# A change to a kernel

A Trainium2 kernel in raw Bass. Each change is traced through the code before it is run; then its result is given, and at the end why.

## The inputs

From the reference program:

~~~python
kernel_name = 'mk_seq_postln_d1_jaxref_r8_49c361'
_drawn_inputs = setup_inputs
def setup_inputs(seed: int=0):
    np.random.seed(seed)
    _w = jnp.asarray
    def _L0_attn_setup():
        import jax, jax.numpy as jnp
        import numpy as np
        N_HEAD = 16
        N_EMBED = 256
        N_BLOCK = 256
        THETA = 10000.0
        def _rope_cos_sin(n_head, head_dim):
            freqs = THETA ** (-(jnp.arange(0, head_dim, 2, dtype=jnp.float32) / head_dim))
            t = jnp.arange(n_head, dtype=jnp.float32)
            ang = jnp.outer(t, freqs)
            return (jnp.cos(ang)[None, :, None, :], jnp.sin(ang)[None, :, None, :])
        def _apply_rope(x, cos, sin):
            B, H, T, hd = x.shape
            xp = x.reshape(B, H, T, hd // 2, 2)
            a, b = (xp[..., 0], xp[..., 1])
            out = jnp.stack([a * cos - b * sin, a * sin + b * cos], axis=-1)
            return out.reshape(B, H, T, hd)
        key = jax.random.key(seed)
        ks = jax.random.split(key, 5)
        E = N_EMBED
        x = jax.random.normal(ks[0], (2, 256, E), dtype=jnp.float32)
        s = 1.0 / np.sqrt(E)
        w_attn = jax.random.normal(ks[1], (E, 3 * E), dtype=jnp.float32) * s
        b_attn = jnp.zeros((3 * E,), dtype=jnp.float32)
        w_proj = jax.random.normal(ks[2], (E, E), dtype=jnp.float32) * s
        b_proj = jnp.zeros((E,), dtype=jnp.float32)
        return {'x': x, 'w_attn': w_attn, 'b_attn': b_attn, 'w_proj': w_proj, 'b_proj': b_proj}
    _L0_attn_in = _L0_attn_setup()
    def _L0_ffn_setup():
        import jax, jax.numpy as jnp
        import numpy as np
        D_MODEL = 256
        FFN = 512
        N_EXPERTS = 8
        TOP_K = 2
        key = jax.random.key(seed)
        k1, k2, k3, k4 = jax.random.split(key, 4)
        scale = 0.02
        hidden_states = jax.random.normal(k1, (4, 128, D_MODEL), dtype=jnp.float32)
        router_w = jax.random.normal(k2, (N_EXPERTS, D_MODEL), dtype=jnp.float32) * scale
        ws = jax.random.normal(k3, (N_EXPERTS, 2 * FFN, D_MODEL), dtype=jnp.float32) * scale
        w2s = jax.random.normal(k4, (N_EXPERTS, D_MODEL, FFN), dtype=jnp.float32) * scale
        return {'hidden_states': hidden_states, 'router_w': router_w, 'ws': ws, 'w2s': w2s}
    _L0_ffn_in = _L0_ffn_setup()
    _d = {'L0_attn_x': _L0_attn_in['x'], 'L0_attn_w_attn': _L0_attn_in['w_attn'], 'L0_attn_b_attn': _L0_attn_in['b_attn'], 'L0_attn_w_proj': _L0_attn_in['w_proj'], 'L0_attn_b_proj': _L0_attn_in['b_proj'], 'L0_ffn_router_w': _L0_ffn_in['router_w'], 'L0_ffn_ws': _L0_ffn_in['ws'], 'L0_ffn_w2s': _L0_ffn_in['w2s']}
    _x0 = _d['L0_attn_x']
    _d['L0_attn_x'] = jax.random.normal(jax.random.fold_in(jax.random.key(seed), 1), (4, 512, 256), dtype=_x0.dtype)
    del _x0
    return _d
def setup_inputs(seed=0):
    import zlib
    import numpy as np
    out = dict(_drawn_inputs(seed))
    spreads = {'L0_attn_b_attn': (0.0, 0.751), 'L0_attn_b_proj': (0.0, 0.1)}
    factors = {'L0_ffn_router_w': 3.812, 'L0_ffn_ws': 3.319, 'L0_ffn_w2s': 3.322}
    for name, (base, spread) in spreads.items():
        noise = np.random.default_rng([zlib.crc32(name.encode()), seed]).standard_normal(out[name].shape)
        drawn = base * np.exp(spread * noise) if base else spread * noise
        out[name] = jnp.asarray(drawn.astype(out[name].dtype))
    for name, factor in factors.items():
        out[name] = (out[name] * factor).astype(out[name].dtype)
    return out
~~~

## The kernel

This version passes the check below. Parts that the changes do not touch are left out, as marked.

~~~python
import concourse.bass as bass
from concourse import mybir
from contextlib import ExitStack
import numpy as np
F32 = mybir.dt.float32
BF16 = mybir.dt.bfloat16
F16 = mybir.dt.float16
I32 = mybir.dt.int32
U32 = mybir.dt.uint32
ALU = mybir.AluOpType
ACT = mybir.ActivationFunctionType
AX = mybir.AxisListType
P = 128
B, T, E = 4, 512, 256
H, HD = 16, 16
NTOK = B * T
NTT = NTOK // P
TT = T // P
KC = E // P
NG = 4
GH = H // NG
NU = B * NG
PARTS = 3
QPART = [0, 0, 0, 1, 2, 1]
KPART = [0, 1, 2, 0, 0, 1]
QRUNS = ((0, 0, 1), (1, 0, 1), (2, 0, 3), (5, 1, 1))
KRUNS = ((0, 0, 3), (3, 0, 1), (4, 0, 2))
SK = HD * len(QPART)
SKM = SK + PARTS * GH
NX, FF, TOPK = 8, 512, 2
REGION = NTOK
# ... lines 32 to 40 stand in the diff
XSCALE = 2.0 ** 11
WSCALE = 2.0 ** 15
# ... lines 43 to 48 stand in the diff
        self.n = 0
    def step(self):
        self.n += 1
        return self.n
def block_kernel(nc, x, xT, w_attn, b_attn, w_proj, b_proj, router_wT, w1T, w2T, cos_sin, cf, cb, kones, tokid, unused, out):
    ctx = ExitStack()
    with ctx:
        def sb(name, shape, dt=F32):
            return ctx.enter_context(nc.sbuf_tensor(name, shape, dt))
        def sem(name):
            return ctx.enter_context(nc.semaphore(name))
# ... lines 60 to 62 left out
        x1_dram = dram("x1_rows", (NTOK + P, 2 * E), F16)
        acc_dram = dram("sum_rows", (NTOK + P, E), F32)
        tok_dram = dram("slot_token", (NSLOT, 2), I32)
        W1 = sb("W1", [P, SPARE + NUNIT * UNIT])
        w1h = W1[:, :].bitcast(F16)
        W2 = sb("W2", [P, 4 * NX * E])
        CF = sb("CF", [P, cf.shape[1]])
        ident = CF[:, 0:P]
        iota8, ebase8 = CF[:, 128:136], CF[:, 136:144]
        thr16, tri8, jidx = CF[:, 144:160], CF[:, 160:224], CF[:, 224:224 + NTAB]
        CB = sb("CB", [P, 8 * P], BF16)
        identb, maskT, tri, onesb = (CB[:, n * P:(n + 1) * P] for n in range(4))
# ... lines 75 to 82 left out
        ONESF = sb("ONESF", [P, P])
        SQ = sb("SQ", [P, KC * NX])
        WLO = sb("WLO", [P, UNIT])
        F2 = [sb(f"F2{n}", [P, 1]) for n in range(2)]
        ROOT = [sb(f"ROOT{n}", [P, 1]) for n in range(2)]
        HALF = sb("HALF", [P, 1])
        SW = sb("SW", [P, 1])
        CW = sb("CW", [P, 1])
        TOK = sb("TOK", [P, NTT], I32)
        TAB = sb("TAB", [1, 2, NTAB], I32)
        K = [sb(f"K{g}", [P, GH, T], BF16) for g in range(NG)]
# ... lines 94 to 101 left out
        NP = [sb(f"NP{p}", [P, TT, PARTS * GH], BF16) for p in range(2)]
# ... lines 103 to 108 left out
        XT1 = sb("XT1", [P, TT, KC, P])
# ... lines 110 to 115 left out
        MRUN = sb("MRUN", [P, NX], BF16)
# ... lines 117 to 143 left out
        NF = sb("NF", [P, NX])
        GE = sb("GE", [P, NX, 16])
        NT = sb("NT", [P, NX])
        CT = sb("CT", [P, NX])
        FT = sb("FT", [P, NX])
        TAKEN = sb("TAKEN", [P, NX])
# ... lines 150 to 156 stand in the diff
        PS = ctx.enter_context(nc.psum_tensor("PS", [P, 8, 512], F32))
        bank = [PS[:, n, :] for n in range(8)]
        Sb = [bank[0], bank[1]]
        STb = [PS[:, 2 + 2 * n:4 + 2 * n, :] for n in range(2)]
        Ob = bank[6]
        MISC = bank[7]
        Ot = MISC.rearrange("p (i h d) -> p i h d", i=TT, h=GH)
        maxb = Ob.bitcast(BF16)
        s_zero, s_wv, s_bqk, s_bv = sem("s_zero"), sem("s_wv"), sem("s_bqk"), sem("s_bv")
        s_wqk = [sem(f"s_wqk{k}") for k in range(KC)]
        s_const, s_rope, s_x = sem("s_const"), sem("s_rope"), [sem(f"s_x{b}") for b in range(B)]
        s_sync = {n: sem("a_" + n) for n in ("init", "one", "dve", "wr", "bias", "bc", "ps", "vps", "qf", "h", "r", "m", "l", "v", "rb")}
        a = s_sync
# ... lines 170 to 176 stand in the diff
        s_xb, s_x1w, s_w, s_sc = sem("s_xb"), sem("s_x1w"), sem("s_w"), sem("s_sc")
        f = {n: sem("c_" + n) for n in ("xt", "xgt", "g", "u", "sil", "h", "th", "ht", "yp", "ys")}
        s_idx, s_g = ([sem(f"s_{n}{q}") for q in range(TRIO)] for n in ("idx", "xg"))
# ... lines 180 to 185 stand in the diff
        V_AFTER = ((0, 1), (2, 3), (4, 5), (6, 7))
        def rope_views(k):
            pair = WA[:, k, 0:2 * E].rearrange("p (q f two) -> p two q f", two=2, q=2)
            turned = WR[:, k, 0:2 * E].rearrange("p (w two f h) -> p two w h f", two=2, f=HD // 2, h=GH)
# ... lines 190 to 194 left out
        def _(sp):
            def load_x(b):
                sp.dma_start(XTB[b], xT[:, b * T:(b + 1) * T].rearrange("(k p) t -> p k t", p=P)).then_inc(s_x[b], 16)
            sp.dma_start(RT, cos_sin.partition_broadcast(P)).then_inc(s_rope, 16)
            for k in range(KC):
                sp.dma_start(WA[:, k, 0:2 * E], w_attn[k * P:(k + 1) * P, 0:2 * E]).then_inc(s_wqk[k], 16)
# ... lines 201 to 214 left out
        def _(act):
# ... lines 216 to 228 left out
            for b in range(B):
                for c in range(4):
# ... lines 231 to 233 left out
                    act.activation(QF[c], bank[c], ACT.Identity, bias=BC[:, c:c + 1]).then_inc(a["qf"], 1)
# ... lines 235 to 242 left out
        def _(dve):
            t = Tally()
            def link(ins):
                ins.then_inc(a["dve"], 1)
                dve.wait_ge(a["dve"], t.step())
            dve.memset(AO[:, 0, :], 0.0).then_inc(a["init"], 1)
# ... lines 249 to 254 stand in the diff
            for p in range(2):
                dve.memset(VA[p][:, :, :, :], float(E) ** 0.5)
            dve.wait_ge(s_rope, 16)
            for k in range(KC):
# ... lines 259 to 268 left out
                dve.tensor_tensor(rodd, heads(tmp[2]), heads(tmp[3]), ALU.add).then_inc(a["wr"], 1)
# ... lines 270 to 334 left out
        def settle(eng, which, value):
            if not isinstance(value, int):
                value = eng.to_reg(value)
                eng.wait_ge(which, 1)
            eng.wait_ge(which, value)
# ... lines 340 to 346 left out
        OUT_AT = {(2, 7): 0, (3, 1): 1}
        POST_AT = {(2, 8): 0, (3, 2): 1}
# ... lines 349 to 363 stand in the diff
            if not isinstance(b, int):
                return True
            return 0 <= b * NG + k - lag < NU
        TB = bank[5:7]
# ... lines 368 to 376 left out
        def _(sp):
            def load_unit(b, g):
                u = b * NG + g
                after(early(b, g, NG), (sp, s["ST"], (u - NG) * NTG + NTG))
                for which, dst, runs in ((1, K[g], KRUNS), (0, Q[g], QRUNS)):
                    for r, part, count in runs:
                        sp.dma_start(dst[r * HD:(r + count) * HD, :, :].rearrange("p h t -> p (h t)"),
                                     qk_dram[which, b, g, part:part + count, :, :, :].rearrange("r d h t -> (r d) (h t)")).then_inc(s_kq[g], 16)
            def load_w1(n):
                at = n * 4 * UNIT
                sp.dma_start(W1[:, SPARE + at:SPARE + at + 4 * UNIT], w1T[:, at:at + 4 * UNIT]).then_inc(s_w1, 16)
            for b in range(B):
                for c in range(4):
                    sp.wait_ge(a["l"], 4 * b + c + 1)
                    for n in range(2):
                        sp.dma_start(qk_dram[c // 2, b, (c % 2) * 2 + n, :, :, :, :].rearrange("r d h t -> (d h) r t"),
                                     PB[c][n * GH * HD:(n + 1) * GH * HD, :, :]).then_inc(s_pb[c], 16)
                if b == 0:
                    for c in range(4):
                        sp.wait_ge(s_pb[c], 32)
                load_unit(0, b)
            for c in range(4):
# ... lines 399 to 417 stand in the diff
            def link(ins):
                ins.then_inc(s["pool"], 1)
                settle(pool, s["pool"], t.step())
# ... lines 421 to 428 left out
            def maxima(b, g):
# ... lines 430 to 432 left out
                part = [NP[p][:, :, r * GH:(r + 1) * GH] for r in range(PARTS)]
# ... lines 434 to 443 left out
                pool.tensor_tensor(RS[:, two, :], VE[:, two, :], MHALF[:, :].unsqueeze(1).broadcast_to([P, 2, 1]), ALU.pow).then_inc(s["rs"], 1)
# ... lines 445 to 449 left out
            def x1_low(b):
                pool.wait_ge(s["x1"], b * 2 + 2)
                pool.wait_ge(s["xh"], b + 1)
                pool.tensor_tensor(X1S[:, :, 1, :], X1[:, :, :], X1S[:, :, 0, :], ALU.subtract).then_inc(s["xl"], 1)
            def residual(b):
                after(early(b, 0, 1), (pool, s_x1w, b * 32))
                settle(pool, s_xb, b * 16 + 16)
                pool.tensor_tensor(XB[:, :, :], XB[:, :, :], BP[:, :].unsqueeze(1).broadcast_to([P, TT, E]), ALU.add).then_inc(s["xb"], 1)
            def pairs(r):
                settle(pool, s_sc, r * (16 * TT * TOPK) + 16)
# ... lines 460 to 470 stand in the diff
                                            PAIR[:, n, k, :], None).then_inc(s_sc, 16)
            def scales():
                pool.wait_ge(s["f2"], 1)
                pool.tensor_tensor(ROOT[0][:, :], F2[1][:, :], MHALF[:, :], ALU.pow)
                pool.tensor_tensor(ROOT[1][:, :], F2[1][:, :], HALF[:, :], ALU.pow).then_inc(s["root"], 1)
                pool.wait_ge(s["root"], 1)
                pool.tensor_scalar(SW[:, :], ROOT[0][:, :], WSCALE, None, ALU.mult).then_inc(s["sc"], 1)
                pool.tensor_scalar(CW[:, :], ROOT[1][:, :], 1.0 / (WSCALE * XSCALE), None, ALU.mult).then_inc(s["sc"], 1)
                pool.wait_ge(s["sc"], 2)
            def weights_low(u):
                pool.wait_ge(s["hi"], u + 1)
# ... lines 482 to 534 stand in the diff
                if j:
# ... lines 536 to 542 stand in the diff
                gather(j)
            for h in range(2):
# ... lines 545 to 560 stand in the diff
            def exps(b, k, n):
                v = b * NG + k - 2
# ... lines 563 to 568 left out
            def ao_columns(b, h, src):
                act.wait_ge(s["at"], b * 2 + h + 1)
                act.activation(XT1[:, 2 * h:2 * h + 2, :, :].rearrange("p n k t -> p (n k t)"), src, ACT.Copy).then_inc(s["atc"], 1)
            def x1_columns(b, h, src):
                act.wait_ge(s["tp"], b * 2 + h + 1)
                act.activation(XT1[:, 2 * h:2 * h + 2, :, :].rearrange("p n k t -> p (n k t)"), src, ACT.Copy, scale=1.0 / XSCALE).then_inc(s["xt"], 1)
            def gate_exp(b):
                act.wait_ge(s["dl"], b + 1)
                act.activation(EX[:, :], DL[:, :], ACT.Exp).then_inc(s["ex"], 1)
            def max_rows(b, k):
                u, g = b * NG + k, (k - 1) % NG
# ... lines 580 to 600 stand in the diff
                act.wait_ge(s["x1"], b * 2 + 2)
                act.activation(X1S[:, :, 0, :], X1[:, :, :], ACT.Copy).then_inc(s["xh"], 1)
            def store_x1(b):
                act.wait_ge(s["xl"], b + 1)
                act.dma_start(x1_dram[bass.ds(b * T, T), :].rearrange("(n p) f -> p n f", p=P), X1S[:, :, :, :].rearrange("p n r f -> p n (r f)")).then_inc(s_x1w, 16)
                act.dma_start(acc_dram[bass.ds(b * T, T), :].rearrange("(n p) f -> p n f", p=P), X1[:, :, :]).then_inc(s_x1w, 16)
            def step(b, k, tails=True, routing=True):
                for n in range(NSG):
# ... lines 609 to 612 left out
                    if n == MAXT_AT and live(b, k, 1):
# ... lines 614 to 621 stand in the diff
                        store_x1(b - 2)
                        act.dma_start(XB[:, :, :], x[(b - 1) * T:b * T, :].rearrange("(n p) f -> p n f", p=P)).then_inc(s_xb, 16)
                    if tails and (k, n) in AT_AT:
                        ao_columns(b - 1, AT_AT[k, n], MISC)
# ... lines 626 to 632 left out
            for k in range(NG):
                step(1, k, routing=False)
            for b in range(2, B):
                for k in range(NG):
                    step(b, k)
# ... lines 638 to 647 stand in the diff
            def silu(j):
                act.wait_ge(f["g"], j + 1)
                act.activation(SIL, G, ACT.Silu, scale=CW[:, :]).then_inc(f["sil"], 1)
            def result(j):
                act.wait_ge(f["yp"], j + 1)
                act.wait_ge(s_idx[j % TRIO], nth(j))
                if j >= TRIO:
                    act.wait_ge(s_acc, (j - TRIO + 1) * 16)
                act.activation(YS[j % TRIO], YP[:, 0:E], ACT.Copy, scale=IDXA[:, j, 1:2].bitcast(F32)).then_inc(f["ys"], 1)
            columns(0)
            for j in range(NTILES):
                if j + 1 < NTILES:
                    columns(j + 1)
# ... lines 661 to 674 stand in the diff
            t = Tally()
            def link(ins):
                ins.then_inc(s["dve"], 1)
                settle(dve, s["dve"], t.step())
            def reduces(b, k, n):
# ... lines 680 to 687 left out
                last.then_inc(s["Sf"], 1)
# ... lines 689 to 714 left out
            def route(r, part):
# ... lines 716 to 731 left out
                    done["float"] = mark(dve.tensor_copy(MIF[:, :, :], MIX[:, :, :]))
# ... lines 733 to 751 left out
                    done["sum"] = mark(dve.tensor_scalar(SM[:, :], EX[:, :], 1.0, 1.0 / XSCALE, ALU.add, ALU.mult))
# ... lines 753 to 760 left out
                elif part == 9:
                    settle(dve, s["dve"], done["slot"])
                    dve.tensor_copy(SLI[:, :, :], SLF[:, :, :]).then_inc(s["slots"], 1)
                    settle(dve, s["dve"], done["first"])
                    dve.tensor_tensor(PAIRF[:, :, 1, 1], PAIRF[:, :, 0, 1], EX[:, :], ALU.mult).then_inc(s["wts"], 1)
                    done["count"] = mark(dve.tensor_reduce(MSUM[:, :], MC[:, :, :].rearrange("p n e -> p e n"), AX.X, ALU.add))
# ... lines 767 to 827 stand in the diff
            def step(b, k, tails=True, routing=True):
                for n in range(NSG):
# ... lines 830 to 833 left out
                    if tails and (k, n) in POST_AT:
                        post(b - 1, POST_AT[k, n], MISC)
                    if routing and not last_steps(b) and (k, n) in ROUTE_AT:
                        route(b - 2, ROUTE_AT[k, n])
# ... lines 838 to 867 stand in the diff
                if j:
                    dve.wait_ge(f["th"], j)
                dve.scalar_tensor_tensor(HH, U, CW[:, :], SIL, ALU.mult, ALU.mult).then_inc(f["h"], 1)
                dve.wait_ge(f["th"], j + 1)
# ... lines 872 to 890 stand in the diff
            def S(b, k, n):
                u, p = b * NG + k, k
                if n == 0:
                    pe.wait_ge(s_kq[k], (b + 1) * (16 * (len(QRUNS) + len(KRUNS))))
# ... lines 895 to 904 left out
            def ST(b, k, n):
# ... lines 906 to 909 left out
                for h in range(GH):
                    for j in range(TT):
                        gr, bk, at = where(h, j)
# ... lines 913 to 918 left out
            def PV(b, k, n, lag=2):
# ... lines 920 to 927 left out
                for j in ((0,), (1, 3), (2,))[n]:
                    for h in range(GH):
                        gr, bk, at = where(h, j)
# ... lines 931 to 988 left out
            def step(b, k, tails=True, routing=True):
# ... lines 990 to 998 left out
                for n in range(NSG):
# ... lines 1000 to 1023 left out
                        x1_T(r, h, reader)
                        reader = (s["xt"], r * 2 + h + 1)
# ... lines 1026 to 1032 stand in the diff
            pe.wait_ge(a["qf"], 4 * B)
            pe.wait_ge(a["v"], 8)
# ... lines 1035 to 1048 stand in the diff
            r = B - 1
            for h in range(2):
                ao_T(r, h, (s["nrm"], NU), TB[h])
# ... lines 1052 to 1055 left out
            def rows_T(j):
                pe.wait_ge(s_g[j % TRIO], nth(j))
# ... lines 1058 to 1062 left out
            def half(j, e, dst, n, done):
                for k in range(KC):
                    for x_part, w_part in ((0, 0), (0, 1), (1, 0)):
                        at = (e + k * NX) * (4 * UNIT) + (2 * n + w_part) * UNIT
# ... lines 1067 to 1084 left out
            def down(j, e):
# ... lines 1086 to 1088 left out
                for k in range(FF // P):
                    last = mm(YP[:, 0:E], HT[:, k, :], W2[:, bass.ds((e + k * NX) * E, E)], start=(k == 0), stop=(k == FF // P - 1))
                last.then_inc(f["yp"], 1)
            pe.wait_ge(s["tab"], 1)
# ... lines 1093 to 1104 stand in the diff
                    rows_T(j + 1)
                up(j, e)
# ... lines 1107 to 1119 stand in the diff
                hidden_T(j)
                e_before = e
            down(NTILES - 1, e_before)
        @block.sync
        def _(sp):
            def fetch(j):
                if j >= TRIO:
                    sp.wait_ge(s_idx[j % TRIO], nth(j) - 16)
# ... lines 1128 to 1139 stand in the diff
        NCHUNK = NTT // CTILES
        s_in, s_out = [sem(f"s_in{c}") for c in range(NCHUNK)], sem("s_out")
        YB = [PT[c // 2][:, c % 2 * CTILES * E:(c % 2 + 1) * CTILES * E].rearrange("p (n f) -> p n f", n=CTILES) for c in range(NCHUNK)]
# ... lines 1143 to 1147 left out
        def _(sp):
            sp.wait_ge(s_acc, 16 * NTILES)
            for q in range(TRIO):
                sp.wait_ge(s_g[q], 16 * (NTILES // TRIO))
            for c in range(NCHUNK):
                sp.dma_start(YB[c], acc_dram[0:NTOK, :].rearrange("(p n) f -> p n f", p=P)[:, c * CTILES:(c + 1) * CTILES, :]).then_inc(s_in[c], 16)
# ... lines 1154 to 1162 left out
                pool.tensor_tensor(RSA[:, row, :], VEA[:, row, :], MHALF[:, :].unsqueeze(1).broadcast_to([P, CTILES, 1]), ALU.pow).then_inc(d["rs"], 1)
# ... lines 1164 to 1238 left out
~~~

## The check

Each version is built for the chip and then run in the instruction-level simulator with its race detector on. The run must end, and the outputs must be finite and agree with the reference within bounds. A version can fail by a data race, a semaphore race, a deadlock, NaN or inf, wrong values, a read of memory that it has not written, or a refusal by the build. The simulator fills memory that was never written with NaN and refuses most reads of bytes that still belong to an earlier tile.

## Change 1, to the kernel above

~~~diff
--- before.py
+++ after.py
@@ -32,9 +32,7 @@
 NTILES = NTOK * TOPK // P + NX - 1
 TRIO = 3
 NTAB = NTILES + TRIO
-NEARLY = ((B - 1) * T * TOPK - NX * (P - 1) + P - 1) // P
-NLATE = NTILES - NEARLY
-NPOOL = 5
+LISTS = [0] + [(n * T * TOPK - NX * (P - 1) + P - 1) // P for n in (B - 2, B - 1)] + [NTILES]
 NSLOT = NX * REGION + NTAB * P
 EPS = 1e-5
 LOW = -3e38
@@ -43,6 +41,8 @@
 UNIT = FF
 NUNIT = KC * NX * 2
 SPARE = 2 * UNIT
+POOL_UNITS = (0, 2, 4, 6, 8, 10, 12, 15, 18, 20)
+DVE_UNITS = tuple(u for u in range(NUNIT) if u not in POOL_UNITS)
 NSG, NTG = 10, 5
 class Tally:
     def __init__(self):
@@ -150,7 +150,7 @@
         STEPS = sb("STEPS", [P, NX])
         LEFT = sb("LEFT", [P, NX])
         G8 = sb("G8", [P, NX, NX])
-        GJ, GP = (XT1[0:1, :, :, :].rearrange("p n k t -> p (n k t)")[:, n * NTAB * NX:(n + 1) * NTAB * NX].rearrange("p (j e) -> p j e", e=NX) for n in range(2))
+        GJ, GP = (K[1][0:1, :, :].rearrange("p h t -> p (h t)").bitcast(F32)[:, n * NTAB * NX:(n + 1) * NTAB * NX].rearrange("p (j e) -> p j e", e=NX) for n in range(2))
         EJ = sb("EJ", [1, NTAB])
         PJ = sb("PJ", [1, NTAB])
         RJ = sb("RJ", [1, NTAB])
@@ -170,7 +170,7 @@
         s_pb = [sem(f"s_pb{c}") for c in range(4)]
         names = ("S", "Sf", "np", "pool", "qm", "ST", "exp", "pv", "va", "ocp", "ot", "rc", "nrm",
                  "mt", "at", "atc", "ap", "res", "x1", "xb", "tp", "xt", "lgp", "lg", "mc", "rkp", "rk", "mrun", "dve", "dl", "ex", "slots",
-                 "cnt", "var", "rs", "wts", "tab", "xh", "xl", "sq", "sqp", "f2", "root", "sc", "hi", "lo", "lop")
+                 "cnt", "nf", "var", "rs", "wts", "tab", "xh", "xl", "sq", "sqp", "f2", "root", "sc", "hi", "lo", "lop")
         s = {n: sem("b_" + n) for n in names}
         s_kq = [sem(f"s_kq{g}") for g in range(NG)]
         s_w1 = sem("s_w1")
@@ -180,6 +180,8 @@
         s_acc = sem("s_acc")
         G, U, XP, HP, YP = bank[0], bank[1], bank[2], bank[3], bank[4]
         XPh = XP.bitcast(F16)
+        def list_of(j):
+            return sum(j >= n for n in LISTS[1:3])
         def nth(j):
             return 16 * (j // TRIO + 1)
         block = ctx.enter_context(nc.Block())
@@ -249,6 +251,8 @@
             dve.memset(ONE[:, :], 1.0).then_inc(a["one"], 1)
             dve.memset(MHALF[:, :], -0.5)
             dve.memset(HALF[:, :], 0.5)
+            dve.memset(TAKEN[:, :], 0.0)
+            dve.memset(STEPS[:, :], 0.0)
             dve.memset(ONESF[:, :], 1.0)
             dve.memset(SQ[:, :], 0.0).then_inc(s["sq"], 1)
             dve.memset(MRUN[:, :], 0.0).then_inc(s["mrun"], 1)
@@ -349,15 +353,18 @@
         XT_AT = {(3, 6): 0, (3, 8): 1}
         LOGITS_AT, GATE_AT, RANKS_AT = (0, 1), (0, 6), (0, 9)
         ROUTE_AT = {(0, 2): 0, (0, 3): 1, (0, 4): 2, (0, 5): 3, (0, 6): 4, (0, 7): 5, (1, 0): 6, (1, 1): 7, (1, 2): 8, (1, 3): 9, (1, 4): 10}
-        SQUARES_AT = {1: 0, 9: 1}
+        SQUARES_AT = {(0, 0, 9): (0, 1), (0, 1, 1): (1, 3), (0, 1, 5): (3, 6), (0, 1, 9): (6, 8), (0, 2, 5): (8, 9), (0, 2, 9): (9, 10),
+                      (0, 3, 1): (10, 11), (0, 3, 9): (11, 12), (1, 0, 1): (12, 13), (1, 0, 9): (13, 14), (1, 1, 1): (14, 15), (1, 1, 9): (15, 16)}
         X1_HIGH_AT, STORE_AT = (3, 9), (0, 5)
-        END_GATE_AT, END_RANKS_AT, END_COUNT_AT = (0, 5), (0, 6), (0, 9)
+        END_GATE_AT, END_RANKS_AT, END_COUNT_AT, END_TABLE_AT = (0, 5), (0, 6), (0, 3), (0, 5)
         END_ROUTE_AT = {(0, 2): (0, 1), (0, 3): (2, 3), (0, 4): (4, 5), (0, 6): (6, 7), (0, 7): (8, 9), (0, 8): (10,)}
-        HIGH_AT = {(B - 1, 0, 5): 0, (B - 1, 0, 9): 1, (B - 1, 1, 5): 2, (B - 1, 1, 9): 3, (B - 1, 3, 1): 4, (B - 1, 3, 9): 5,
-                   (B, 0, 7): 6, (B, 0, 9): 7, (B, 1, 1): 8, (B, 1, 3): 9, (B, 1, 5): 10, (B, 1, 7): 11, (B, 1, 9): 12}
-        LOW_AT = {(0, 1): (5, 6), (0, 5): (6, 7), (0, 9): (7, 8), (1, 2): (8, 9), (1, 4): (9, 10), (1, 6): (10, 11), (1, 8): (11, 12), (1, 9): (12, 13)}
-        ACT_SPLITS = (13, 20), (20, NUNIT)
-        DVE_SPLITS = (13, 19), (19, NUNIT)
+        FIRST_UNIT = {(1, 2): 0, (1, 3): 2, (2, 0): 4, (2, 1): 6, (2, 2): 8, (2, 3): 10, (3, 0): 12, (3, 1): 15, (3, 2): 18, (3, 3): 20}
+        POOL_LOW_AT = FIRST_UNIT
+        HIGH_AT = {(*at, n): u + i for at, u in FIRST_UNIT.items() for i, n in enumerate((1, 4, 7) if u in (12, 15) else (1, 5))} | \
+                  {(B, 0, 1): 22, (B, 0, 5): 23, (B, 0, 7): 24, (B, 0, 9): 25, (B, 1, 1): 26, (B, 1, 3): 27, (B, 1, 5): 28, (B, 1, 7): 29, (B, 1, 9): 30}
+        LOW_AT = {(*at, n): u + 1 + i for at, u in FIRST_UNIT.items() for i, n in enumerate((6, 9) if u in (12, 15) else (7,))} | \
+                 {(B, 0, 1): 22, (B, 0, 5): 23, (B, 0, 9): 24, (B, 1, 0): 25, (B, 1, 2): 26, (B, 1, 4): 27, (B, 1, 6): 28, (B, 1, 8): 29, (B, 1, 9): 30}
+        LAST_UNITS = 31, NUNIT
         def last_steps(b):
             return isinstance(b, int) and b == B
         def live(b, k, lag):
@@ -399,19 +406,14 @@
                 sp.wait_ge(s_pb[c], 32 * B)
             sp.dma_start(XB[:, :, :], x[0:T, :].rearrange("(n p) f -> p n f", p=P)).then_inc(s_xb, 16)
             sp.wait_ge(a["v"], 8)
-            for n in range(4):
+            for n in range(8):
                 load_w1(n)
             for g in range(NG):
                 load_unit(1, g)
-                if g == 0:
-                    sp.wait_ge(s_w1, 4 * 16)
-                load_w1(4 + g)
+                sp.dma_start(W2[:, g * NX * E:(g + 1) * NX * E], w2T[:, g * NX * E:(g + 1) * NX * E]).then_inc(s_w, 16)
             for b in range(2, B):
                 for g in range(NG):
                     load_unit(b, g)
-                    if g % 2 == 0:
-                        at = ((b - 2) * 2 + g // 2) * (NX * E)
-                        sp.dma_start(W2[:, bass.ds(at, NX * E)], w2T[:, bass.ds(at, NX * E)]).then_inc(s_w, 16)
         @block.gpsimd
         def _(pool):
             t = Tally()
@@ -460,11 +462,6 @@
                 link(pool.tensor_copy(PAIR[:, :, :, 0], TOK[:, bass.ds(r * TT, TT)].unsqueeze(2).broadcast_to([P, TT, TOPK])))
                 settle(pool, s["slots"], r + 1)
                 settle(pool, s["wts"], r + 1)
-            def scatter(r, part):
-                if part == 0:
-                    pairs(r)
-                for n in range(2 * part, 2 * part + 2):
-                    scatter_rows(n)
             def scatter_rows(n):
                 for k in range(TOPK):
                     pool.indirect_dma_start(tok_dram, bass.IndirectOffsetOnAxis(ap=SLI[:, n, k:k + 1], axis=0),
@@ -482,53 +479,60 @@
                 link(pool.tensor_scalar(WLO[:, :], W1[:, SPARE + u * UNIT:SPARE + (u + 1) * UNIT], SW[:, :], None, ALU.mult))
                 pool.tensor_tensor(w1h[:, (2 * u + 1) * UNIT:(2 * u + 2) * UNIT], WLO[:, :], w1h[:, 2 * u * UNIT:(2 * u + 1) * UNIT],
                                    ALU.subtract).then_inc(s["lop"], 1)
-                pool.wait_ge(s["lop"], u + 1)
+                pool.wait_ge(s["lop"], POOL_UNITS.index(u) + 1)
+            def loaded(b, k):
+                if b * NG + k + 1 < NU:
+                    pool.wait_ge(s_kq[(k + 1) % NG], ((b * NG + k + 1) // NG + 1) * (16 * (len(QRUNS) + len(KRUNS))))
             pool.wait_ge(s_const, 10 * 16)
             pool.wait_ge(a["v"], 8)
             def step(b, k, tails=True, routing=True):
                 if live(b, k, 1):
                     fill_v(b, k)
-                if b == B - 1 and k == 0:
-                    weights_low(0)
+                if b >= 3 and k == 0:
+                    loaded(b, k)
+                    for n in (2, 3):
+                        scatter_rows(n)
+                if (b, k) in POOL_LOW_AT and k != 2:
+                    weights_low(POOL_LOW_AT[b, k])
+                if routing and k == 1:
+                    pairs(b - 2)
+                if routing and k in (1, 2):
+                    loaded(b, k)
+                    scatter_rows(k - 1)
+                if (b, k) in POOL_LOW_AT and k == 2:
+                    weights_low(POOL_LOW_AT[b, k])
                 if tails and k >= 2:
                     inverse_std(b - 1, k - 2)
                 if tails and k == 3:
                     normal_rows(b - 1, 1)
-                    if b == B - 1:
-                        weights_low(3)
-                if routing and k == 1:
-                    scatter(b - 2, 0)
                 if live(b, k, 0):
                     maxima(b, k)
-                if routing and k == 1:
-                    scatter(b - 2, 1)
                 if not early(b, k, NG) and k == 1:
                     residual(b - 1)
                 if tails and k == 2:
                     normal_rows(b - 1, 0)
                 if tails and k == 3:
                     x1_low(b - 1)
-                if b == B - 1 and k in (0, 2, 3):
-                    weights_low((1, None, 2, 4)[k])
             for k in range(NG):
                 step(0, k, False, False)
             for k in range(NG):
+                if k == 2:
+                    scales()
                 step(1, k, routing=False)
             for b in range(2, B):
                 for k in range(NG):
-                    if (b, k) == (B - 1, 0):
-                        scales()
                     step(b, k)
             step(B, 0, False, False)
-            for part in range(2):
-                scatter(B - 2, part)
+            pairs(B - 2)
+            for n in range(TT):
+                scatter_rows(n)
             residual(B - 1)
             def gather(j):
                 q = j % TRIO
                 pool.wait_ge(s_idx[q], nth(j))
                 if j >= TRIO:
                     pool.wait_ge(f["xt"], j - TRIO + 1)
-                rows = x1_dram[0:(B - 1) * T, :] if j < NEARLY else x1_dram
+                rows = x1_dram[0:(B - 2 + list_of(j)) * T, :]
                 pool.indirect_dma_start(XG[q], None, rows, bass.IndirectOffsetOnAxis(ap=IDXA[:, j, 0:1], axis=0)).then_inc(s_g[q], 16)
             def add_result(j):
                 pool.wait_ge(f["ys"], j + 1)
@@ -536,7 +540,7 @@
                     pool.wait_ge(s_acc, j * 16)
                 pool.indirect_dma_start(acc_dram, bass.IndirectOffsetOnAxis(ap=IDXA[:, j, 0:1], axis=0), YS[j % TRIO], None,
                                         compute_op=ALU.add).then_inc(s_acc, 16)
-            pool.wait_ge(s_x1w, 32 * (B - 1))
+            pool.wait_ge(s_x1w, 32 * (B - 2))
             pool.wait_ge(s_zero, 2 * 16)
             pool.wait_ge(s["pv"], 3 * NU)
             for j in range(TRIO):
@@ -545,16 +549,16 @@
                 inverse_std(B - 1, h)
                 normal_rows(B - 1, h)
             for j in range(NTILES):
-                if j + TRIO == NEARLY:
-                    pool.wait_ge(s_x1w, 32 * B)
+                if j + TRIO in LISTS[1:3]:
+                    pool.wait_ge(s_x1w, 32 * (B - 2 + list_of(j + TRIO)))
                 if j + TRIO < NTILES:
                     gather(j + TRIO)
                 if j:
                     add_result(j - 1)
-                if j == 4:
+                if j == 6:
                     pairs(B - 1)
-                if 4 <= j < 8:
-                    scatter_rows(j - 4)
+                if 6 <= j < 10:
+                    scatter_rows(j - 6)
             add_result(NTILES - 1)
         @block.scalar
         def _(act):
@@ -580,21 +584,21 @@
                 act.wait_ge(s["mt"], u)
                 act.activation(Q[g][SK:SKM, :, :], maxb[SK:SKM, 0:T].unsqueeze(1).broadcast_to([PARTS * GH, GH, T]),
                                ACT.Copy).then_inc(s["qm"], 1)
-            def squares(b, i):
-                c = (b - 1) * NX + i
-                if i == 0:
-                    settle(act, s_w1, b * 64)
-                settle(act, s["sq"], c + 1)
-                act.activation(W1[:, 0:SPARE], W1[:, bass.ds(SPARE + c * 2 * UNIT, 2 * UNIT)], ACT.Square,
-                               accum_out=SQ[:, bass.ds(c, 1)]).then_inc(s["sq"], 1)
+            def squares(first, last):
+                for c in range(first, last):
+                    if c % 2 == 0:
+                        act.wait_ge(s_w1, (c // 2 + 1) * 16)
+                    act.wait_ge(s["sq"], c + 1)
+                    act.activation(W1[:, 0:SPARE], W1[:, SPARE + c * 2 * UNIT:SPARE + (c + 1) * 2 * UNIT], ACT.Square,
+                                   accum_out=SQ[:, c:c + 1]).then_inc(s["sq"], 1)
             def weights_high(units):
                 for u in range(*units):
                     if u == 0:
                         act.wait_ge(s["sc"], 2)
-                    if 2 <= u <= NPOOL + 1:
-                        act.wait_ge(s["lop"], u - 1)
+                    if u - 2 in POOL_UNITS:
+                        act.wait_ge(s["lop"], POOL_UNITS.index(u - 2) + 1)
                     elif u >= 2:
-                        act.wait_ge(s["lo"], u - 1 - NPOOL)
+                        act.wait_ge(s["lo"], DVE_UNITS.index(u - 2) + 1)
                     act.activation(w1h[:, 2 * u * UNIT:(2 * u + 1) * UNIT], W1[:, SPARE + u * UNIT:SPARE + (u + 1) * UNIT], ACT.Copy,
                                    scale=SW[:, :]).then_inc(s["hi"], 1)
             def x1_high(b):
@@ -614,8 +618,8 @@
                         max_rows(b, k)
                     if routing and (k, n) == (END_GATE_AT if last_steps(b) else GATE_AT):
                         gate_exp(b - 2)
-                    if b in (1, 2) and n in SQUARES_AT:
-                        squares(b, 2 * k + SQUARES_AT[n])
+                    if (b, k, n) in SQUARES_AT:
+                        squares(*SQUARES_AT[b, k, n])
                     if (b, k, n) in HIGH_AT:
                         weights_high((HIGH_AT[b, k, n], HIGH_AT[b, k, n] + 1))
                     if b >= 2 and (k, n) == STORE_AT:
@@ -638,10 +642,9 @@
             for k in range(3):
                 step(B, k, tails=False)
             act.activation(EX0[:, :], ONE[:, :], ACT.Silu)
-            weights_high(ACT_SPLITS[0])
+            weights_high(LAST_UNITS)
             for h in range(2):
                 ao_columns(B - 1, h, TB[h])
-            weights_high(ACT_SPLITS[1])
             def columns(j):
                 act.wait_ge(f["xt"], j + 1)
                 act.activation(XGT[j % TRIO].rearrange("p r k t -> p (r k t)"), XPh[:, 0:2 * E], ACT.Copy).then_inc(f["xgt"], 1)
@@ -661,14 +664,14 @@
                 silu(j)
                 if j:
                     result(j - 1)
-                if j == 0:
+                if j == 2:
                     for h in range(2):
                         x1_columns(B - 1, h, TB[h])
                     x1_high(B - 1)
-                elif j == 1:
+                elif j == 3:
+                    gate_exp(B - 1)
+                elif j == 4:
                     store_x1(B - 1)
-                elif j == 2:
-                    gate_exp(B - 1)
             result(NTILES - 1)
         @block.vector
         def _(dve):
@@ -767,61 +770,46 @@
                 elif part == 10:
                     settle(dve, s["dve"], done["count"])
                     dve.tensor_tensor(MRUN[:, :], MRUN[:, :], MSUM[:, :], ALU.add).then_inc(s["mrun"], 1)
-            def weights_low(units):
-                for u in range(*units):
-                    dve.wait_ge(s["hi"], u + 1)
-                    dve.scalar_tensor_tensor(w1h[:, (2 * u + 1) * UNIT:(2 * u + 2) * UNIT], W1[:, SPARE + u * UNIT:SPARE + (u + 1) * UNIT], SW[:, :],
-                                             w1h[:, 2 * u * UNIT:(2 * u + 1) * UNIT], ALU.mult, ALU.subtract).then_inc(s["lo"], 1)
-            def early_table():
-                dve.wait_ge(s["cnt"], 1)
-                link(dve.tensor_copy(NF[:, :], bank[0][:, 0:NX]))
-                link(dve.tensor_tensor(GE[:, :, 1:16], NF[:, :].unsqueeze(2).broadcast_to([P, NX, 15]),
-                                       thr16[:, 1:16].unsqueeze(1).broadcast_to([P, NX, 15]), ALU.is_ge))
-                link(dve.tensor_reduce(FT[:, :], GE[:, :, 1:16], AX.X, ALU.add))
-                link(dve.tensor_tensor(G8[:, :, :], tri8.rearrange("p (a b) -> p a b", a=NX),
-                                       FT[:, :].unsqueeze(1).broadcast_to([P, NX, NX]), ALU.mult))
-                link(dve.tensor_reduce(CT[:, :], G8[:, :, :], AX.X, ALU.add))
-                places(0, NEARLY)
-                link(dve.tensor_tensor(GP[:, 0:NEARLY, :], GJ[:, 0:NEARLY, :], FT[0:1, :].unsqueeze(1).broadcast_to([1, NEARLY, NX]), ALU.mult))
-                link(dve.tensor_reduce(PJ[:, 0:NEARLY], GP[:, 0:NEARLY, :], AX.X, ALU.add))
-                link(dve.tensor_tensor(PJ[:, 0:NEARLY], jidx[0:1, 0:NEARLY], PJ[:, 0:NEARLY], ALU.subtract))
-                link(dve.tensor_scalar(PJ[:, 0:NEARLY], PJ[:, 0:NEARLY], float(P), None, ALU.mult))
-                entries(0, NEARLY)
-                link(dve.tensor_tensor(TAKEN[:, :], FT[:, :], CT[:, :], ALU.subtract))
-                link(dve.tensor_scalar(TAKEN[:, :], TAKEN[:, :], float(NEARLY), 0.0, ALU.add, ALU.max))
-                link(dve.tensor_tensor(TAKEN[:, :], TAKEN[:, :], FT[:, :], ALU.min))
-                dve.tensor_tensor(STEPS[:, 0:NX - 1], TAKEN[:, 1:NX], TAKEN[:, 0:NX - 1], ALU.subtract)
-                link(dve.tensor_scalar(STEPS[:, NX - 1:NX], TAKEN[:, NX - 1:NX], -1.0, None, ALU.mult))
-            def places(first, count):
-                link(dve.tensor_tensor(GJ[:, 0:count, :], CT[0:1, :].unsqueeze(1).broadcast_to([1, count, NX]),
-                                       jidx[0:1, 0:count].unsqueeze(2).broadcast_to([1, count, NX]), ALU.is_le))
-                link(dve.tensor_reduce(EJ[:, 0:count], GJ[:, 0:count, :], AX.X, ALU.add))
-            def entries(first, count):
-                link(dve.scalar_tensor_tensor(RJ[:, 0:count], EJ[:, 0:count], float(REGION), PJ[:, 0:count], ALU.mult, ALU.add))
-                link(dve.tensor_copy(TAB[:, 0, first:first + count], RJ[:, 0:count]))
-                dve.tensor_scalar(TAB[:, 1, first:first + count], EJ[:, 0:count], float(NX - 1), None, ALU.min).then_inc(s["tab"], 1)
-            def late_table(part):
+            def weights_low(u):
+                dve.wait_ge(s["hi"], u + 1)
+                dve.scalar_tensor_tensor(w1h[:, (2 * u + 1) * UNIT:(2 * u + 2) * UNIT], W1[:, SPARE + u * UNIT:SPARE + (u + 1) * UNIT], SW[:, :],
+                                         w1h[:, 2 * u * UNIT:(2 * u + 1) * UNIT], ALU.mult, ALU.subtract).then_inc(s["lo"], 1)
+            def table(i, part):
+                first, count, full = LISTS[i], LISTS[i + 1] - LISTS[i], i < 2
                 if part == 0:
-                    dve.wait_ge(s["cnt"], 2)
-                    link(dve.tensor_copy(NF[:, :], MISC[:, 0:NX]))
-                    link(dve.tensor_tensor(GE[:, :, :], NF[:, :].unsqueeze(2).broadcast_to([P, NX, 16]),
-                                           thr16.unsqueeze(1).broadcast_to([P, NX, 16]), ALU.is_gt))
-                    link(dve.tensor_reduce(NT[:, :], GE[:, :, :], AX.X, ALU.add))
+                    dve.wait_ge(s["cnt"], i + 1)
+                    dve.tensor_copy(NF[:, :], (bank[0], MISC, MISC)[i][:, 0:NX]).then_inc(s["nf"], 1)
+                    dve.wait_ge(s["nf"], i + 1)
+                    least = 1 if full else 0
+                    link(dve.tensor_tensor(GE[:, :, least:16], NF[:, :].unsqueeze(2).broadcast_to([P, NX, 16 - least]),
+                                           thr16[:, least:16].unsqueeze(1).broadcast_to([P, NX, 16 - least]), ALU.is_ge if full else ALU.is_gt))
+                    link(dve.tensor_reduce(FT[:, :], GE[:, :, least:16], AX.X, ALU.add))
                 elif part == 1:
-                    link(dve.tensor_tensor(LEFT[:, :], NT[:, :], TAKEN[:, :], ALU.subtract))
+                    link(dve.tensor_tensor(LEFT[:, :], FT[:, :], TAKEN[:, :], ALU.subtract))
                     dve.tensor_tensor(NT[:, :], LEFT[:, :], STEPS[:, :], ALU.subtract)
                     link(dve.tensor_tensor(G8[:, :, :], tri8.rearrange("p (a b) -> p a b", a=NX),
                                            LEFT[:, :].unsqueeze(1).broadcast_to([P, NX, NX]), ALU.mult))
                     link(dve.tensor_reduce(CT[:, :], G8[:, :, :], AX.X, ALU.add))
                 elif part == 2:
-                    places(NEARLY, NLATE)
+                    link(dve.tensor_tensor(GJ[:, 0:count, :], CT[0:1, :].unsqueeze(1).broadcast_to([1, count, NX]),
+                                           jidx[0:1, 0:count].unsqueeze(2).broadcast_to([1, count, NX]), ALU.is_le))
+                    link(dve.tensor_reduce(EJ[:, 0:count], GJ[:, 0:count, :], AX.X, ALU.add))
                 elif part == 3:
-                    link(dve.tensor_tensor(GP[:, 0:NLATE, :], GJ[:, 0:NLATE, :], NT[0:1, :].unsqueeze(1).broadcast_to([1, NLATE, NX]), ALU.mult))
-                    link(dve.tensor_reduce(PJ[:, 0:NLATE], GP[:, 0:NLATE, :], AX.X, ALU.add))
-                    link(dve.tensor_tensor(PJ[:, 0:NLATE], jidx[0:1, 0:NLATE], PJ[:, 0:NLATE], ALU.subtract))
+                    link(dve.tensor_tensor(GP[:, 0:count, :], GJ[:, 0:count, :], NT[0:1, :].unsqueeze(1).broadcast_to([1, count, NX]), ALU.mult))
+                    link(dve.tensor_reduce(PJ[:, 0:count], GP[:, 0:count, :], AX.X, ALU.add))
+                    link(dve.tensor_tensor(PJ[:, 0:count], jidx[0:1, 0:count], PJ[:, 0:count], ALU.subtract))
                 elif part == 4:
-                    link(dve.tensor_scalar(PJ[:, 0:NLATE], PJ[:, 0:NLATE], TAKEN[0:1, 0:1], float(P), ALU.add, ALU.mult))
-                    entries(NEARLY, NLATE)
+                    link(dve.tensor_scalar(PJ[:, 0:count], PJ[:, 0:count], TAKEN[0:1, 0:1], float(P), ALU.add, ALU.mult))
+                    link(dve.scalar_tensor_tensor(RJ[:, 0:count], EJ[:, 0:count], float(REGION), PJ[:, 0:count], ALU.mult, ALU.add))
+                    link(dve.tensor_copy(TAB[:, 0, first:first + count], RJ[:, 0:count]))
+                    dve.tensor_scalar(TAB[:, 1, first:first + count], EJ[:, 0:count], float(NX - 1), None, ALU.min).then_inc(s["tab"], 1)
+                elif part == 5:
+                    link(dve.tensor_tensor(FT[:, :], LEFT[:, :], CT[:, :], ALU.subtract))
+                    link(dve.tensor_scalar(FT[:, :], FT[:, :], float(count), 0.0, ALU.add, ALU.max))
+                    link(dve.tensor_tensor(FT[:, :], FT[:, :], LEFT[:, :], ALU.min))
+                    link(dve.tensor_tensor(TAKEN[:, :], TAKEN[:, :], FT[:, :], ALU.add))
+                    dve.tensor_tensor(STEPS[:, 0:NX - 1], TAKEN[:, 1:NX], TAKEN[:, 0:NX - 1], ALU.subtract)
+                    link(dve.tensor_scalar(STEPS[:, NX - 1:NX], TAKEN[:, NX - 1:NX], -1.0, None, ALU.mult))
             def x1_low(b):
                 settle(dve, s["xh"], b + 1)
                 dve.tensor_tensor(X1S[:, :, 1, :], X1[:, :, :], X1S[:, :, 0, :], ALU.subtract).then_inc(s["xl"], 1)
@@ -838,30 +826,31 @@
                     if last_steps(b) and (k, n) in END_ROUTE_AT:
                         for part in END_ROUTE_AT[k, n]:
                             route(b - 2, part)
-                    if last_steps(b) and (k, n) == END_COUNT_AT:
-                        early_table()
-                    if last_steps(b) and (k, n) in LOW_AT:
-                        weights_low(LOW_AT[k, n])
+                    if last_steps(b) and (k, n) == END_TABLE_AT:
+                        for part in range(6):
+                            table(0, part)
+                    if (b, k, n) in LOW_AT:
+                        weights_low(LOW_AT[b, k, n])
             dve.wait_ge(s_const, 10 * 16)
             dve.tensor_copy(IDH[:, :], ident)
             dve.wait_ge(s_zero, 2 * 16)
             for k in range(NG):
                 step(0, k, False, False)
             for k in range(NG):
+                if k == 2:
+                    dve.wait_ge(s["sqp"], 1)
+                    link(dve.tensor_reduce(F2[0][:, :], bank[0][:, 0:KC * NX], AX.X, ALU.add))
+                    dve.tensor_scalar(F2[1][:, :], F2[0][:, :], 1e-30, None, ALU.max).then_inc(s["f2"], 1)
                 step(1, k, routing=False)
             for b in range(2, B):
                 for k in range(NG):
-                    if (b, k) == (B - 1, 0):
-                        dve.wait_ge(s["sqp"], 1)
-                        link(dve.tensor_reduce(F2[0][:, :], bank[0][:, 0:KC * NX], AX.X, ALU.add))
-                        dve.tensor_scalar(F2[1][:, :], F2[0][:, :], 1e-30, None, ALU.max).then_inc(s["f2"], 1)
                     step(b, k)
             for k in range(3):
                 step(B, k, tails=False)
-            weights_low(DVE_SPLITS[0])
+            for u in range(*LAST_UNITS):
+                weights_low(u)
             for h in range(2):
                 post(B - 1, h, TB[h])
-            weights_low(DVE_SPLITS[1])
             for j in range(NTILES):
                 dve.wait_ge(f["sil"], j + 1)
                 dve.wait_ge(f["u"], j + 1)
@@ -872,19 +861,21 @@
                 if j:
                     dve.wait_ge(f["yp"], j)
                 dve.tensor_copy(HT.rearrange("p k t -> p (k t)"), HP).then_inc(f["ht"], 1)
-                if j == 0:
+                if j < 3:
+                    for part in (2 * j, 2 * j + 1):
+                        table(1, part)
+                elif j == 3:
                     x1_low(B - 1)
-                elif j == 1:
                     for part in range(4):
                         route(B - 1, part)
-                elif j == 2:
+                elif j == 4:
                     for part in range(4, 6):
                         route(B - 1, part)
-                elif j == 3:
+                elif j == 5:
                     for part in range(6, 11):
                         route(B - 1, part)
-                elif 5 <= j < 10:
-                    late_table(j - 5)
+                elif 7 <= j < 12:
+                    table(2, j - 7)
         @block.tensor
         def _(pe):
             mm = nc.tensor.matmul
@@ -1026,7 +1017,7 @@
                     if routing and (k, n) == (END_RANKS_AT if last_steps(b) else RANKS_AT):
                         ranks(b - 2, reader)
                     if last_steps(b) and (k, n) == END_COUNT_AT:
-                        pe.wait_ge(s["mrun"], B)
+                        pe.wait_ge(s["mrun"], B - 1)
                         pe.wait_ge(s["Sf"], NU * NSG)
                         mm(bank[0][:, 0:NX], onesb, MRUN[:, :], start=True, stop=True).then_inc(s["cnt"], 1)
             pe.wait_ge(s_const, 10 * 16)
@@ -1035,14 +1026,14 @@
             for k in range(NG):
                 step(0, k, False, False)
             for k in range(NG):
+                if k == 2:
+                    pe.wait_ge(s["sq"], KC * NX + 1)
+                    pe.wait_ge(s["Sf"], (NG + 2) * NSG)
+                    mm(bank[0][:, 0:KC * NX], ONESF[:, :], SQ[:, :], start=True, stop=True).then_inc(s["sqp"], 1)
+                    pe.wait_ge(s["f2"], 1)
                 step(1, k, routing=False)
             for b in range(2, B):
                 for k in range(NG):
-                    if (b, k) == (B - 1, 0):
-                        pe.wait_ge(s["sq"], KC * NX + 1)
-                        pe.wait_ge(s["Sf"], b * NG * NSG)
-                        mm(bank[0][:, 0:KC * NX], ONESF[:, :], SQ[:, :], start=True, stop=True).then_inc(s["sqp"], 1)
-                        pe.wait_ge(s["f2"], 1)
                     step(b, k)
             for k in range(3):
                 step(B, k, tails=False)
@@ -1093,12 +1084,12 @@
             pe.wait_ge(s_w, 16 * (FF // P))
             pe.wait_ge(s["exp"], NU * NTG)
             rows_T(0)
-            pe.wait_ge(s["lop"], NPOOL)
-            pe.wait_ge(s["lo"], NUNIT - NPOOL)
+            pe.wait_ge(s["lop"], len(POOL_UNITS))
+            pe.wait_ge(s["lo"], len(DVE_UNITS))
             e_before = None
             for j in range(NTILES):
-                if j == NEARLY:
-                    pe.wait_ge(s["tab"], 2)
+                if j in LISTS[1:3]:
+                    pe.wait_ge(s["tab"], list_of(j) + 1)
                 e = expert(j)
                 gate(j, e)
                 if j + 1 < NTILES:
@@ -1107,13 +1098,17 @@
                 if j:
                     down(j - 1, e_before)
                 if j == 0:
+                    pe.wait_ge(s["mrun"], B)
+                    mm(MISC[:, 0:NX], onesb, MRUN[:, :], start=True, stop=True).then_inc(s["cnt"], 1)
+                elif j == 2:
                     for h in range(2):
                         x1_T(r, h, None, TB[h])
-                elif j == 1:
+                elif j == 3:
+                    pe.wait_ge(s["nf"], 2)
                     logits(r, None)
-                elif j == 3:
+                elif j == 5:
                     ranks(r, (s["lg"], B))
-                elif j == 5:
+                elif j == 7:
                     pe.wait_ge(s["rk"], B)
                     pe.wait_ge(s["mrun"], B + 1)
                     mm(MISC[:, 0:NX], onesb, MRUN[:, :], start=True, stop=True).then_inc(s["cnt"], 1)
@@ -1128,12 +1123,13 @@
                 at = sp.value_load(TAB[0:1, 0, j:j + 1], min_val=0, max_val=NSLOT - P)
                 sp.dma_start(IDXA[:, j, :], tok_dram[bass.ds(at, P), :]).then_inc(s_idx[j % TRIO], 16)
             sp.wait_ge(s["tab"], 1)
-            sp.wait_ge(s_sc, 16 * TT * TOPK * (B - 1) + 16)
-            for j in range(NEARLY):
-                fetch(j)
-            sp.wait_ge(s["tab"], 2)
-            sp.wait_ge(s_sc, 16 * TT * TOPK * B + 16)
-            for j in range(NEARLY, NTILES):
+            sp.wait_ge(s_sc, 16 * TT * TOPK * (B - 2) + 16)
+            for i in range(1, 3):
+                for j in range(LISTS[i - 1], LISTS[i]):
+                    fetch(j)
+                sp.wait_ge(s["tab"], i + 1)
+                sp.wait_ge(s_sc, 16 * TT * TOPK * (B - 2 + i) + 16)
+            for j in range(LISTS[2], NTILES):
                 fetch(j)
         d = {n: sem("d_" + n) for n in ("stat", "var", "ve", "rs", "nm", "out")}
         CTILES = 2
~~~

### Trace

1. Hunks in order.
- Constants: `LISTS` replaces `NEARLY`/`NLATE`; `POOL_UNITS`, `DVE_UNITS` replace `NPOOL`.
- `GJ`, `GP` move from `XT1` to `K[1]` viewed as F32. New semaphore `nf`; new `list_of`.
- DVE memsets of `TAKEN` and `STEPS`.
- Schedules for squares, high halves, low halves and count/table.
- SP: eight `load_w1` in one loop; `sp.wait_ge(s_w1, 4 * 16)` removed; W2 loads moved to b=1.
- Pool: scatters split over steps behind `loaded`; scales before step (1,2); gather bounds per list.
- ACT: `squares(first, last)` with new `s_w1` waits; `weights_high` waits by unit index; tail order.
- DVE: one `table(i, part)` for three lists. PE: `sqp` moved to before (1,2), `cnt` three times. SP fetch in three lists.

2. Lists. n=2: (2048-1016+127)//128 = 9; n=3: (3072-889)//128 = 17; NTILES = 39. So `LISTS` = [0, 9, 17, 39], with counts 9, 8, 22. NTAB = 42, and `GJ` plus `GP` need 2*42*8 = 672 F32. `K[1]` holds 4*512 BF16 = 1024 F32, so they fit. `K` is created above this line.

3. Does `K[1]` still have a reader when DVE writes `GJ`? Its last unit is 13. `table(0, 0)` first waits `dve.wait_ge(s["cnt"], 1)`, raised by a PE matmul in step (B,0), n=3, behind `pe.wait_ge(s["Sf"], NU * NSG)`. Unit 13's matmuls are earlier on PE, whose matmuls complete in program order by the Trainium skill's TensorE page. The DMA into `K[1]` came before PE's `s_kq` wait. Closed.

4. Table arithmetic. List 0: `TAKEN` = `STEPS` = 0 from the memsets, so `LEFT` = `FT` and `NT` = `LEFT`. Part 5 takes clip(`LEFT` - `CT` + count, 0, `LEFT`) and adds it to `TAKEN`. For list 1, the sum of `NT` over earlier experts is start - (TAKEN[e]-TAKEN[0]); part 4 adds `TAKEN[0:1, 0:1]` back, so the slot is j - start + TAKEN[e]. Full tiles cover 9, then 17. List 2 uses `is_gt` from threshold 0. `tab` rises to 1, 2, 3, matching `list_of(j) + 1` on PE and `i + 1` on SP. Consistent.

5. `MRUN` and `MISC`. The first count waits `mrun` 3 (memset plus two routes). Route(2) part 10 runs at (0,8), after DVE has waited `cnt` 1 at (0,5), so the read precedes the write. The second count at j=0 waits `mrun` 4 and goes to `MISC`; DVE raises `nf` to 2; PE waits `nf` 2 at j=3 before logits. The third, at j=7, waits `rk` B and `mrun` 5. Ordered.

6. Split units. DVE order from `LOW_AT` is 1,3,5,7,9,11,13,14,16,17,19,21,22..30, then 31, which is `DVE_UNITS` exactly. Pool order is 0,2,...,12,15,18,20, which is `POOL_UNITS`. High u overwrites words u*512, the source of unit u-2, and waits `lop` or `lo` at that unit's index plus 1. For u=22, unit 20 is Pool's tenth: `lop` 10. Unit 31 waits on unit 29 through `lo`. Sound.

7. Scatters. Batch 0: `pairs(0)` and row 0 at (2,1), row 1 at (2,2), rows 2 and 3 at (3,0). `pairs(1)` at (3,1) waits `s_sc` 144 = 16 + 8*16, the full count, before `PAIR` is rewritten. Batch 1 ends at step(B,0). SP waits 272, 400, 528, and no later scatter is issued before `pairs` sees the same total. DVE's rewrite of `SLI` in part 9 shows no `s_sc` wait; the neighbouring route lines are left out, so this stays undecided. `loaded(3,0)` waits `s_kq[1]` at 4*96, whose loads need only ST of unit 9, which has passed; no cycle shows.

8. Scales before (1,2). Squares end with c=15 at (1,1,9), so `sq` reaches 17. PE waits `sq` 17 and `Sf` 60, covering units 0 to 5, then writes bank 0 and waits `f2` before the next S. DVE waits `sqp` after its step (1,1); Pool waits `f2` after its own. ACT's unit 0 waits `sc` 2, by which time the scratch in `W1[:, 0:SPARE]` is done with. No cycle in the printed lines.

9. The W1 loads. SP now runs
`for n in range(8): load_w1(n)`
where each ends `.then_inc(s_w1, 16)` and none waits. All eight can be in flight together on one semaphore. The reader is
`if c % 2 == 0: act.wait_ge(s_w1, (c // 2 + 1) * 16)`.
First trip, c=0: wait 16, then read `W1[:, SPARE:SPARE + 1024]`, half of load 0's 2048 columns. Middle, c=8: wait 80, meant as load 4. Last, c=14: wait 128, which is every increment.

10. Does 16 mean that load 0 has landed? The Trainium skill's DMA page says completion is not FIFO per issuing engine, and that with two DMAs in flight on one semaphore a wait for an earlier one can pass on the later one's early increments. Each 128-partition load is spread over 16 SDMA engines, each posting +1. If one engine is late with load 0 while another has already finished load 1, the count is 16 with part of load 0 missing. Does anything else order load 0 before ACT's read? `settle`-like waits on `s["sq"]` do not order load 0. SP itself waits for nothing on `s_w1` between the loads.

11. How did the earlier code meet this? ACT waited `b * 64`: at b=1 four loads, all that could be outstanding, because SP held `sp.wait_ge(s_w1, 4 * 16)` before load 4. At b=2 the wait was 128, the total. Both waits covered the complete set of issued increments. The diff deletes that gate and adds waits at 16 to 112, seven of which different sets of increments can meet. Is a same-queue exemption available? The page denies one. The suspicion stands: the wait is ambiguous, and the read of `W1` behind it is unordered with its load.

12. W2 loads: four on `s_w`, with a single wait of `16 * (FF // P)` = 64, the full total. That one is safe. `s_kq[g]` is still waited at whole units of 96, and a reload of the same g waits ST of the previous unit.

13. Gathers: `pool.wait_ge(s_x1w, 64)`, then 96 at j=6 and 128 at j=14. The stores of batch 3 are issued at ACT's j=4, and row bounds 1024, 1536, 2048 match the lists. ACT j=2..4, DVE j=3..5 and PE j=2..5 chain forward without a cycle.

14. Weighing. Table, splits and count order hold on the printed lines. The one fault found is met early, at (0,0,9): ACT's wait for 16 on `s_w1` with up to eight loads outstanding. The ambiguity is a property of the program on every schedule, although stale data depends on timing. It is a wait that different increments can meet, so a semaphore race is expected ahead of the data race on `W1` that follows from it.

Verdict before the run: it fails with a semaphore race (chance of passing: 13 in 100).

### Result

The version failed with a semaphore race.

~~~text
SemaphoreRace: Activation (I-1532) waits for semaphore $183 s_w1 >= 16, which can be met by SP (I-517) (incremented it to 16) and also by SP (I-524) (incremented it to 128): on hardware the wait may pass after either.
~~~

## Trying a fix

Steps 9 to 11 found this fault: SP (I-517) and SP (I-524) are increments among the eight ungated `load_w1` transfers, and Activation (I-1532) is the c=0 wait for 16 on `s_w1`. Each load needs its own semaphore, waited at 16, which keeps all eight in flight.

~~~diff
--- before.py
+++ after.py
@@ -174,5 +174,5 @@
         s = {n: sem("b_" + n) for n in names}
         s_kq = [sem(f"s_kq{g}") for g in range(NG)]
-        s_w1 = sem("s_w1")
+        s_w1 = [sem(f"s_w1{n}") for n in range(NUNIT // 4)]
         s_xb, s_x1w, s_w, s_sc = sem("s_xb"), sem("s_x1w"), sem("s_w"), sem("s_sc")
         f = {n: sem("c_" + n) for n in ("xt", "xgt", "g", "u", "sil", "h", "th", "ht", "yp", "ys")}
@@ -392,5 +392,5 @@
             def load_w1(n):
                 at = n * 4 * UNIT
-                sp.dma_start(W1[:, SPARE + at:SPARE + at + 4 * UNIT], w1T[:, at:at + 4 * UNIT]).then_inc(s_w1, 16)
+                sp.dma_start(W1[:, SPARE + at:SPARE + at + 4 * UNIT], w1T[:, at:at + 4 * UNIT]).then_inc(s_w1[n], 16)
             for b in range(B):
                 for c in range(4):
@@ -588,5 +588,5 @@
                 for c in range(first, last):
                     if c % 2 == 0:
-                        act.wait_ge(s_w1, (c // 2 + 1) * 16)
+                        act.wait_ge(s_w1[c // 2], 16)
                     act.wait_ge(s["sq"], c + 1)
                     act.activation(W1[:, 0:SPARE], W1[:, SPARE + c * 2 * UNIT:SPARE + (c + 1) * 2 * UNIT], ACT.Square,
~~~

Every semaphore of the list gets one load, so 16 can only mean that this load has landed; c runs over 0 to 15 and meets all eight. Seven more semaphores are taken, and the printed ones leave room for them. A left-out use of `s_w1` would break the build. The larger risk is a second fault that the early one hid: the earlier W1 and W2 loads over left-out aliases, or the split scatters against `SLI`. Chance of passing: 66 in 100.

The patched version stopped with an error in the simulator.

~~~text
ValueError: Out of bounds access - some indices were bigger than the bounds check: 2047. The first is 2103 as a uint32, in I-1302.
~~~

### A second try, on top of the first

The run no longer stops at `s_w1`: the first fault is gone, and another that it hid now shows. I-1302 is an indirect access limited to index 2047, and it meets 2103. `NTOK` is 4 * 512 = 2048, and `x1_dram` has `NTOK + P` = 2176 rows, so 2103 is row 55 of the extra 128, likely where filler slots point. The change set `rows = x1_dram[0:(B - 2 + list_of(j)) * T, :]`; for j from 17, `list_of(j)` is 2 and the bound 4 * 512 = 2048. The earlier code gave its last list the whole `x1_dram`, which step 13 missed. Lists 0 and 1 hold full tiles only, so 1024 and 1536 stay right. A repair can restore the whole tensor for list 2 alone.

~~~diff
--- before.py
+++ after.py
@@ -533,5 +533,5 @@
                 if j >= TRIO:
                     pool.wait_ge(f["xt"], j - TRIO + 1)
-                rows = x1_dram[0:(B - 2 + list_of(j)) * T, :]
+                rows = x1_dram[0:(B - 2 + list_of(j)) * T, :] if list_of(j) < 2 else x1_dram
                 pool.indirect_dma_start(XG[q], None, rows, bass.IndirectOffsetOnAxis(ap=IDXA[:, j, 0:1], axis=0)).then_inc(s_g[q], 16)
             def add_result(j):
~~~

With 2176 rows the limit becomes 2175, the last of the extra 128 rows. The gather of tile 17 is issued at j=14 after `s_x1w` 128 and after `s_zero`, so all batches and likely the extra rows are written, and the wider view meets no pending store. Tiles 0 to 16 keep their narrow views, apart from the stores of later batches. What remains is a fault later in the run, in the third table or in the moved tail. Chance of passing: 84 in 100.

The patched version passed the check.

The run confirms per-load semaphores and the full view of `x1_dram` together: the first hunk alone stopped on the bound, the second was not run alone, and the version was not run on a chip. It is a cure, adding no wait and keeping all eight loads in flight, at the price of seven semaphores. In try 1, "Each load needs its own semaphore" is too strong: `sp.wait_ge` between loads would also order them, giving up their overlap. Where filler slots point was a guess at left-out lines.

## Why change 1 failed

First fault: a count names one DMA only if increments of a later DMA cannot fill it. The Trainium skill's DMA page says that completion is not FIFO per issuing engine. Before the change, ACT waited for 64 and 128, and `sp.wait_ge(s_w1, 4 * 16)` stood before load 4, so 64 needed every increment of loads 0 to 3, with load 4 issued only after them, and 128 needed every increment of all eight.

Second fault: where an index above the bound is an error, as here, a gather's view must cover every index that its list can hold, filler included. Full tiles need only rows of finished batches; the last list also takes partly filled tiles. The removed `if j < NEARLY else x1_dram` had given all late tiles the `NTOK + P` rows.

A chip could be harmed by the first fault: the same page records stale reads on trn2 from two DMAs in flight on one semaphore. This kernel on a chip: not run.

The trace in hindsight. The forecast of a semaphore race was right; steps 9 to 11 decided it, and step 10 gives the mechanism.

Step 11 is too strong in "Both waits covered the complete set of issued increments". ACT may reach its wait for 64 when load 4 is already issued; the wait was safe because that load's increments are ordered after the 64 that it counts.

Step 7 is false in "`s_kq[1]` at 4*96": `QRUNS` has 4 entries and `KRUNS` 3, so a unit adds 7*16 = 112 and the wait is 448. Step 12 repeats it in "whole units of 96"; it is 112.

Step 13 is false in "row bounds 1024, 1536, 2048 match the lists": the last list also reaches rows past 2047, as the index 2103 in the message shows. The run after the first try stopped on that bound, so it was a second fault, which the early race had hidden.

The patched version passed, so the check found no race in the split scatters; the lines that protect `SLI` in step 7 stay left out. The `W1` data race that step 14 expected to follow is removed with the shared semaphore.

To carry over. When a change issues several DMAs without waits on one semaphore and waits for partial counts, check that every increment which a wait does not count is ordered after that wait or after the increments that it counts; otherwise the count does not show which load has landed. When it also narrows an indirect access's view, check the view against filler indices as well as real ones.
